# Padding of the routed-token regions moved after the scatters, tile table listing full tiles before partial ones, pad tile placed in the shared arena, separate ones tiles

A Trainium2 kernel in raw Bass, reviewed for correctness before it was run.

## The reference

~~~python
import numpy as np
import jax
import jax.numpy as jnp
def _softmax(x, axis=-1):
    return jax.nn.softmax(x, axis=axis)
def _gelu(x):
    return jax.nn.gelu(x, approximate=True)
def _silu(x):
    return jax.nn.silu(x)
def _sigmoid(x):
    return jax.nn.sigmoid(x)
def _layernorm(x, axis=-1, eps=1e-05):
    m = jnp.mean(x, axis=axis, keepdims=True)
    v = jnp.var(x, axis=axis, keepdims=True)
    return (x - m) / jnp.sqrt(v + eps)
def _scatter_add(tgt, idx, src, axis=0):
    return tgt.at[idx].add(src)
def _segment_sum(src, seg, n):
    return jax.ops.segment_sum(src, seg, n)
kernel_name = 'mk_seq_preln_d1_jaxref_r4_16c52b'
def setup_inputs(seed: int=0):
    np.random.seed(seed)
    _w = jnp.asarray
    def _L0_attn_setup():
        import jax, jax.numpy as jnp
        import numpy as np
        B, N, D = (2, 512, 256)
        H, DH = (16, 64)
        SOFTCLAMP = 50.0
        SCALE = DH ** (-0.5)
        key = jax.random.key(seed)
        ks = jax.random.split(key, 5)
        std = D ** (-0.5)
        return {'x': jax.random.normal(ks[0], (B, N, D), dtype=jnp.float32), 'Wq': jax.random.normal(ks[1], (H * DH, D), dtype=jnp.float32) * std, 'Wk': jax.random.normal(ks[2], (H * DH, D), dtype=jnp.float32) * std, 'Wv': jax.random.normal(ks[3], (H * DH, D), dtype=jnp.float32) * std, 'Wo': jax.random.normal(ks[4], (D, H * DH), dtype=jnp.float32) * std}
    _L0_attn_in = _L0_attn_setup()
    def _L0_ffn_setup():
        import jax, jax.numpy as jnp
        import numpy as np
        D, FF, E, K = (256, 256, 8, 2)
        B, S = (4, 256)
        def _gelu(x):
            return jax.nn.gelu(x, approximate=False)
        key = jax.random.key(seed)
        ks = jax.random.split(key, 12)
        s = 0.02
        return {'x': jax.random.normal(ks[0], (B, S, D), jnp.float32), 'gate_w': jax.random.normal(ks[1], (D, E), jnp.float32) * s, 'gate_b': jnp.zeros((E,), jnp.float32), 'sw1': jax.random.normal(ks[2], (D, FF), jnp.float32) * s, 'sb1': jnp.zeros((FF,), jnp.float32), 'sw2': jax.random.normal(ks[3], (FF, D), jnp.float32) * s, 'sb2': jnp.zeros((D,), jnp.float32), 'w1': jax.random.normal(ks[4], (E, D, FF), jnp.float32) * s, 'b1': jnp.zeros((E, FF), jnp.float32), 'w2': jax.random.normal(ks[5], (E, FF, D), jnp.float32) * s, 'b2': jnp.zeros((E, D), jnp.float32)}
    _L0_ffn_in = _L0_ffn_setup()
    _d = {'L0_attn_x': _L0_attn_in['x'], 'L0_attn_Wq': _L0_attn_in['Wq'], 'L0_attn_Wk': _L0_attn_in['Wk'], 'L0_attn_Wv': _L0_attn_in['Wv'], 'L0_attn_Wo': _L0_attn_in['Wo'], 'L0_ffn_gate_w': _L0_ffn_in['gate_w'], 'L0_ffn_gate_b': _L0_ffn_in['gate_b'], 'L0_ffn_sw1': _L0_ffn_in['sw1'], 'L0_ffn_sb1': _L0_ffn_in['sb1'], 'L0_ffn_sw2': _L0_ffn_in['sw2'], 'L0_ffn_sb2': _L0_ffn_in['sb2'], 'L0_ffn_w1': _L0_ffn_in['w1'], 'L0_ffn_b1': _L0_ffn_in['b1'], 'L0_ffn_w2': _L0_ffn_in['w2'], 'L0_ffn_b2': _L0_ffn_in['b2']}
    _x0 = _d['L0_attn_x']
    _d['L0_attn_x'] = jax.random.normal(jax.random.fold_in(jax.random.key(seed), 1), (16, 512, 256), dtype=_x0.dtype)
    del _x0
    return _d
def reference(L0_attn_x, L0_attn_Wq, L0_attn_Wk, L0_attn_Wv, L0_attn_Wo, L0_ffn_gate_w, L0_ffn_gate_b, L0_ffn_sw1, L0_ffn_sb1, L0_ffn_sw2, L0_ffn_sb2, L0_ffn_w1, L0_ffn_b1, L0_ffn_w2, L0_ffn_b2):
    def _L0_attn_ref(x, Wq, Wk, Wv, Wo):
        import jax, jax.numpy as jnp
        import numpy as np
        B, N, D = (2, 512, 256)
        H, DH = (16, 64)
        SOFTCLAMP = 50.0
        SCALE = DH ** (-0.5)
        b, n, _ = x.shape
        q = jnp.einsum('bnd,fd->bnf', x, Wq).reshape(b, n, H, DH).transpose(0, 2, 1, 3)
        k = jnp.einsum('bnd,fd->bnf', x, Wk).reshape(b, n, H, DH).transpose(0, 2, 1, 3)
        v = jnp.einsum('bnd,fd->bnf', x, Wv).reshape(b, n, H, DH).transpose(0, 2, 1, 3)
        sim = jnp.einsum('bhid,bhjd->bhij', q, k) * SCALE
        sim = SOFTCLAMP * jnp.tanh(sim / SOFTCLAMP)
        causal = jnp.tril(jnp.ones((n, n), dtype=bool))
        sim = jnp.where(causal, sim, jnp.finfo(sim.dtype).min)
        attn = jax.nn.softmax(sim, axis=-1)
        out = jnp.einsum('bhij,bhjd->bhid', attn, v)
        out = out.transpose(0, 2, 1, 3).reshape(b, n, H * DH)
        return jnp.einsum('bnf,df->bnd', out, Wo)
    def _L0_ffn_ref(x, gate_w, gate_b, sw1, sb1, sw2, sb2, w1, b1, w2, b2):
        import jax, jax.numpy as jnp
        import numpy as np
        D, FF, E, K = (256, 256, 8, 2)
        B, S = (4, 256)
        def _gelu(x):
            return jax.nn.gelu(x, approximate=False)
        Bb, Ss, Dm = x.shape
        t = x.reshape(-1, Dm)
        T = t.shape[0]
        shared = _gelu(t @ sw1 + sb1) @ sw2 + sb2
        probs = jax.nn.softmax(t @ gate_w + gate_b, axis=-1)
        topk_p, topk_i = jax.lax.top_k(probs, K)
        combine = jnp.zeros((T, E), t.dtype).at[jnp.arange(T)[:, None], topk_i].set(topk_p)
        h = _gelu(jnp.einsum('td,edf->etf', t, w1) + b1[:, None, :])
        y = jnp.einsum('etf,efd->etd', h, w2) + b2[:, None, :]
        routed = jnp.einsum('te,etd->td', combine, y)
        return (routed + shared).reshape(Bb, Ss, Dm)
    x = L0_attn_x
    x = x + _L0_attn_ref(_layernorm(x, axis=-1), L0_attn_Wq, L0_attn_Wk, L0_attn_Wv, L0_attn_Wo)
    x = x + _L0_ffn_ref(_layernorm(x, axis=-1), L0_ffn_gate_w, L0_ffn_gate_b, L0_ffn_sw1, L0_ffn_sb1, L0_ffn_sw2, L0_ffn_sb2, L0_ffn_w1, L0_ffn_b1, L0_ffn_w2, L0_ffn_b2)
    return x
_drawn_inputs = setup_inputs
def setup_inputs(seed=0):
    import zlib
    import numpy as np
    out = dict(_drawn_inputs(seed))
    spreads = {'L0_ffn_gate_b': (0.0, 0.521),
     'L0_ffn_sb1': (0.0, 0.536),
     'L0_ffn_sb2': (0.0, 0.1),
     'L0_ffn_b1': (0.0, 0.8),
     'L0_ffn_b2': (0.0, 0.332)}
    factors = {'L0_ffn_w1': 4.301, 'L0_ffn_w2': 4.011}
    for name, (base, spread) in spreads.items():
        noise = np.random.default_rng([zlib.crc32(name.encode()), seed]).standard_normal(out[name].shape)
        drawn = base * np.exp(spread * noise) if base else spread * noise
        out[name] = jnp.asarray(drawn.astype(out[name].dtype))
    for name, factor in factors.items():
        out[name] = (out[name] * factor).astype(out[name].dtype)
    return out
~~~

## The kernel before

This version passed the check below.

Parts that the change does not touch are left out, as marked.

~~~python
from contextlib import ExitStack
import concourse.bass as bass
from concourse import mybir
F32 = mybir.dt.float32
F32R = mybir.dt.float32r
I32 = mybir.dt.int32
ALU = mybir.AluOpType
ACT = mybir.ActivationFunctionType
AX = mybir.AxisListType
P = 128
D = 256
DC = D // P
NSEQ, N = 16, 512
NT = N // P
TOKENS = NSEQ * N
H, DH = 16, 64
PAIRS = H // 2
QUAD = 4
QD = P // QUAD
PROBS = 4
HD = H * DH
FF = 256
FC = FF // P
E = 8
K = 2
SOFTCLAMP = 50.0
SCALE = DH ** -0.5
EPS = 1e-5
RSQRT_GUESS = float(0x5F3759DF)
NEWTON = 3
LN_STEPS = 4 + 3 * NEWTON
SCORE_UNITS = [[(0, 0)], [(1, 0), (3, N - P)], [(2, 0)]]
UNIT_COLS = [N, N, N // 2]
REGION = TOKENS + P
IDLE_ROW = E * REGION
ROWS = IDLE_ROW + P
GOES_TO, WEIGHT = (D + 3, 0), (D + 2, 1)
TOKEN, BASE = 2, D + 4
FIRST, SECOND = slice(TOKEN, BASE + D), slice(0, TOKEN + D)
ROW = BASE + D
FIRST_ROW, SECOND_ROW = D + 2 + D, TOKEN + D
NOWHERE = 1 << 20
TILES = TOKENS // P + E - 1
XIN, YOUT, BATCH = 12, 4, 8
def ring_plan():
    def scores(i, p):
        return [("scores", i, p, u) for u in UNIT_ORDER]
    units = [("turn1", 0, 0, 0), ("qk", 0, 0, 0)]
    for i in range(NSEQ):
        for p in range(PAIRS):
            units += scores(i, p)
            if p + 1 < PAIRS:
                units += [("qk", i, p + 1, 0)]
# ... lines 54 to 65 left out
UNIT_ORDER = (2, 0, 1)
V_UNITS = {1: (0, 1, 2), 2: (3,)}
FFN_UNITS = {4: ("turn2",), 5: ("gate", "hidden"), 7: ("pos", "out")}
LATE_UNITS = {5: "logits"}
LAST_UNITS = ["turn2", "gate", "logits", "hidden", "pos", "out"]
RING = ring_plan()
AT = {unit: n for n, unit in enumerate(RING)}
EMPTIED_BY_ACT = ("scores", "v", "hidden")
EMPTIED = []
# ... lines 75 to 77 left out
def block_program(nc, x, wqT, wkT, wvT, woT, gate_w, gate_b_rows, w1s, w1, w2s, w2,
                  b1s_cols, bias_cols, out):
    first = nc.dram_tensor("first", (ROWS, FIRST_ROW), F32).ap()
    second = nc.dram_tensor("second", (ROWS, SECOND_ROW), F32).ap()
    base = nc.dram_tensor("base", (ROWS, D), F32).ap()
    with ExitStack() as ctx:
        def sb(name, shape, dt=F32, stack=ctx):
            return stack.enter_context(nc.sbuf_tensor(name, shape, dt))
        def ps(name, shape):
            return ctx.enter_context(nc.psum_tensor(name, shape, F32))
        def sem(name):
            return ctx.enter_context(nc.semaphore(name))
        GATE = DC * E
# ... lines 91 to 107 left out
                         for name in ("w_k", "w_q", "w_v"))
        w_o = [w[:, :].rearrange("p (k d) -> p k d", k=PAIRS) for w in split["w_o"]]
        w_g = [w[:, 0:GATE + P] for w in split["w_1"]]
        w_1 = [w[:, GATE:].rearrange("p (c f) -> p c f", c=DC) for w in split["w_1"]]
        w_2 = [w[:, :].rearrange("p (c d) -> p c d", c=FC) for w in split["w_2"]]
        sb2_rows = sb("sb2_rows", [P, D], F32R)
        b1s = sb("b1s", [P, FC])
        gate_b = sb("gate_b", [E, 1])
        ident = sb("ident", [P, P])
        ones_r = sb("ones_r", [P, P], F32R)
        ones = ones_r[:, :].bitcast(F32)
        bias_of = [sb(f"bias_of{k}", [P, P], F32R) for k in (1, 2)]
        earlier = sb("earlier", [P, P], F32R)
        lower = sb("lower", [P, E, E])
        token_ids = sb("token_ids", [P, NT], I32)
        tile_no = sb("tile_no", [P, 1])
        region = sb("region", [P, K, E])
        weights_at = sb("weights_at", [P, K, E])
        with ExitStack() as under:
            gelu = sb("gelu", [P, FC, N], F32, under)
# ... lines 128 to 133 left out
        BIAS = E * D // P
# ... lines 135 to 144 left out
        greater = sb("greater", [P, NT, E, E])
        equal = sb("equal", [P, NT, E, E])
        rank = sb("rank", [P, NT, E])
        chosen = sb("chosen", [P, K, NT, E], F32R)
        place = sb("place", [P, K, NT, E])
        taken = sb("taken", [P, K, NT + 1, E])
        totals_of = sb("totals_of", [P, K, NT, E])
        slots = sb("slots", [P, K, NT, 1])
        slot_ids = sb("slot_ids", [P, K, NT], I32)
        tiles_of = sb("tiles_of", [P, K, E])
        starts = sb("starts", [P, K, E])
        ends = sb("ends", [P, K, E])
        before = equal[:, 0:K, :, :]
        mine = sb("mine", [P, K, E])
        found = sb("found", [P, 3, K, E])
        looked_up = sb("looked_up", [P, 3, K, 1])
        table_cols = sb("table_cols", [P, 2, K])
        table = sb("table", [2 * K, P], I32)
        early_at = sb("early_at", [P, E], I32)
        pad_at = sb("pad_at", [P, K, E], I32)
        pad = sb("pad", [P, ROW])
        with ExitStack() as arena:
            x_next = sb("x_next", [P, NT, D], F32, arena)
            x_res = sb("x_res", [P, NT, D], F32, arena)
            xnT = [sb(f"xnT{s}", [P, DC, N], F32R, arena) for s in ("h", "l")]
            v = sb("v", [P, NT, HD], F32, arena)
            kT = sb("kT", [P, 2, N], F32R, arena)
            oT = [sb(f"oT{s}", [P, N], F32R, arena) for s in ("h", "l")]
            weighed = sb("weighed", [P, N], F32, arena)
            probs = [[sb(f"prob{k}{u}", [P, 2, UNIT_COLS[u]], F32, arena) for u in range(3)]
                     for k in reversed(range(PROBS))][::-1]
            key_sum = [sb(f"key_sum{k}", [P, 2, N - P], F32, arena) for k in range(2)]
            norm = sb("norm", [P, N], F32, arena)
            qT = sb("qT", [P, 2, N], F32R, arena)
            q_lo = sb("q_lo", [P, 2, N], F32R, arena)
        with ExitStack() as arena:
            xin = [sb(f"xin{k}", [P, ROW], F32, arena) for k in range(XIN)]
            xinT = [[sb(f"xinT{k}{s}", [P, DC, P], F32R, arena) for s in ("h", "l")] for k in range(2)]
            act_out = [sb(f"act_out{k}", [P, FF], F32, arena) for k in range(2)]
            actT = [[sb(f"actT{k}{s}", [P, FC, P], F32R, arena) for s in ("h", "l")] for k in range(2)]
            y_out = [sb(f"y_out{k}", [P, D], F32, arena) for k in range(YOUT)]
        head_rows = [slice(0, DH), slice(DH, P)]
        earlier_f = norm[:, 0:P]
        ring = [ps(f"ring{k}", [P, 2, N]) for k in range(2)]
        acc = ps("acc", [P, 2, N])
        bank_o = ps("bank_o", [P, N])
        bank_d = ps("bank_d", [P, N])
        acc_tiles = acc[:, :, :].rearrange("p b (t d) -> p b t d", d=D)
        small_loaded = sem("small_loaded")
        hi_split = sem("hi_split")
        lo_split = sem("lo_split")
# ... lines 196 to 225 left out
        h_steps = sem("h_steps")
        slot_steps = sem("slot_steps")
        first_sent = sem("first_sent")
        second_sent = sem("second_sent")
        e_hi = sem("e_hi")
        e_lo = sem("e_lo")
        bias_split = sem("bias_split")
        bias_placed = sem("bias_placed")
        pad_ready = sem("pad_ready")
        early_known = sem("early_known")
        pad_known = sem("pad_known")
        idle_padded = sem("idle_padded")
        later_padded = sem("later_padded")
        table_turned = sem("table_turned")
        cols_ready = sem("cols_ready")
        ones_copied = sem("ones_copied")
        lo_first = sem("lo_first")
        table_steps = sem("table_steps")
        table_ready = sem("table_ready")
# ... lines 245 to 269 left out
            cols("w_2", 0, FC * D, rows(w2s)),
        ]
        loaded = [sem(f"loaded{k}") for k in range(len(loads))]
        parts = [("w_k", 0), ("w_q", 1), ("w_o", 3), ("w_1", 5), ("w_2", 6)]
        x_tiles = x.rearrange("s (t p) d -> s p t d", p=P)
        out_rows = out.rearrange("s n d -> (s n) d")
        def tile_list():
            return [(k, j) for k in range(K) for j in range(TILES)]
        TILE = tile_list()
        EARLY = 2 * NT + 1
        LATER_SPLIT = {2: 2, 3: 3, 4: 4}
        SLOT_STEPS = NT + 5
        block = ctx.enter_context(nc.Block())
        @block.sync
        def _(sp):
            sp.dma_start(x_next[:, :, :], x_tiles[0]).then_inc(xnext_loaded, 16)
            for k, (dst, src) in enumerate(loads):
                sp.dma_start(dst, src).then_inc(loaded[k], 16)
                if k == 3:
                    sp.dma_start(bias_raw[:, :], bias_cols).then_inc(small_loaded, 16)
                    sp.dma_start(b1s[:, :], b1s_cols).then_inc(small_loaded, 16)
                    sp.dma_start(gate_b[:, :], gate_b_rows).then_inc(small_loaded, 16)
            sp.wait_ge(pad_ready, 2)
            sp.dma_start(first[IDLE_ROW:ROWS, :], pad[:, FIRST]).then_inc(idle_padded, 16)
            sp.dma_start(second[IDLE_ROW:ROWS, :], pad[:, SECOND]).then_inc(idle_padded, 16)
            sp.dma_start(base[IDLE_ROW:ROWS, :], pad[:, BASE:]).then_inc(idle_padded, 16)
            sp.wait_ge(bias_split, 2)
            sp.wait_ge(const2_ready, 1)
            for m, part in enumerate(bias_part):
                for k in range(K):
                    sp.dma_start(b_rows[k * QD + m:k * QD + m + 1, :].bitcast(F32),
                                 part[:, k * BIAS:(k + 1) * BIAS].bitcast(F32)).then_inc(bias_placed, 16)
                sp.dma_start(sb2_rows[m:m + 1, :].bitcast(F32),
                             part[:, 2 * BIAS:].bitcast(F32)).then_inc(bias_placed, 16)
            for i in range(NSEQ):
                if i + 1 < NSEQ:
                    sp.wait_ge(ring_full, AT["turn1", i, 0, 0] + 1)
                    sp.dma_start(x_next[:, :, :], x_tiles[i + 1]).then_inc(xnext_loaded, 16)
                if i >= 1:
                    sp.wait_ge(residual_added, i)
                sp.dma_start(x_res[:, :, :], x_tiles[i]).then_inc(xres_loaded, 16)
            def load_experts(k, dst, src):
                for c in range(DC):
                    sp.dma_start(dst[:, c, :].rearrange("p (e f) -> p e f", e=E),
                                 src.rearrange("e (c p) f -> c p e f", p=P)[c]).then_inc(experts_loaded[k], 16)
            def rows_from(where, cells, most=IDLE_ROW):
                return nc.values_load_multi_w_load_instructions(
                    where, engines=(mybir.EngineType.SP,), min_val=0, max_val=most,
                    skip_runtime_bounds_check_because="counts of at most 8192 tokens in a region, or the idle block")[1]
            sp.wait_ge(early_known, 1)
            early_rows = rows_from(early_at[0:1, :], E, IDLE_ROW - EARLY * P)
            for b in range(EARLY):
                for e in range(E):
                    sp.dma_start(first[b * P:, :][bass.ds(early_rows[e], P), :], pad[:, FIRST]).then_inc(padded, 16)
            sp.wait_ge(ring_full, AT["qk", NSEQ - 1, PAIRS - 1, 0] + 1)
            load_experts(0, raw_e1, w1)
            sp.wait_ge(projected, NSEQ * PAIRS)
            load_experts(1, raw_e2, w2)
            sp.wait_ge(pad_known, 1)
            pad_rows = rows_from(pad_at[0:1, :, :].rearrange("p k e -> p (k e)"), K * E)
            sp.wait_ge(first_sent, NSEQ * NT * 16)
            sp.wait_ge(idle_padded, 16 * 3)
            sp.wait_ge(table_ready, 1)
            def load_base(n):
                sp.dma_start(xin[n % XIN][:, BASE:],
                             base[bass.ds(tile_rows[n], P), :]).then_inc(base_loaded[n % XIN], 16)
            LAG = 2
            tile_rows = {}
            for n, (k, j) in enumerate(TILE):
                if j % BATCH == 0:
                    loaded_rows = rows_from(table[k:k + 1, j:j + BATCH], BATCH)
                    tile_rows.update({n + m: row for m, row in enumerate(loaded_rows) if j + m < TILES})
                if n == XIN:
                    for e in range(E):
                        row = pad_rows[E + e]
                        sp.dma_start(second[bass.ds(row, P), :], pad[:, SECOND]).then_inc(later_padded, 16)
                        sp.dma_start(base[bass.ds(row, P), :], pad[:, BASE:]).then_inc(later_padded, 16)
                if n == TILES:
                    sp.wait_ge(second_sent, NSEQ * NT * 16)
                    sp.wait_ge(later_padded, 16 * 2 * E)
                if n >= XIN:
                    sp.wait_ge(sent[(n - XIN) % YOUT], 16 * ((n - XIN) // YOUT + 1))
                at = xin[n % XIN]
                if k == 0:
                    sp.dma_start(at[:, FIRST], first[bass.ds(tile_rows[n], P), :]).then_inc(xin_loaded[n % XIN], 16)
                else:
                    sp.dma_start(at[:, SECOND],
                                 second[bass.ds(tile_rows[n], P), :]).then_inc(xin_loaded[n % XIN], 16)
                if n == TILES + LAG:
                    for m in range(YOUT):
                        sp.wait_ge(sent[m], 16 * len([t for t in range(TILES) if t % YOUT == m]))
                if n >= TILES + LAG:
                    load_base(n - LAG)
            for n in range(len(TILE) - LAG, len(TILE)):
                load_base(n)
            for m in range(YOUT):
                sp.wait_ge(sent[m], 16 * len([t for t in range(len(TILE)) if t % YOUT == m]))
        @block.gpsimd
        def _(pool):
            nc.gpsimd.memset(ident[:, :], 0.0)
            nc.gpsimd.memset(ones, 1.0)
            nc.gpsimd.memset(earlier_f, 1.0)
            def clear_pad():
                nc.gpsimd.memset(pad[:, :], 0.0).then_inc(pad_ready, 1)
            def finish_pad():
                nc.gpsimd.iota(pad[:, GOES_TO[0]:GOES_TO[0] + 1].bitcast(I32), [[0, 1]], base=NOWHERE,
                               channel_multiplier=0)
                nc.gpsimd.iota(pad[:, GOES_TO[1]:GOES_TO[1] + 1].bitcast(I32), [[0, 1]], base=NOWHERE,
                               channel_multiplier=0).then_inc(pad_ready, 1)
            clear_pad()
            nc.gpsimd.memset(lower[:, :, :], 1.0)
            nc.gpsimd.memset(q_lo[:, :, :].bitcast(F32), 0.0)
            nc.gpsimd.memset(sb2_rows[:, :].bitcast(F32), 0.0).then_inc(const_ready, 1)
            pool.wait_ge(const_ready, 1)
            nc.gpsimd.affine_select(out=ident[:, :], in_=ident[:, :], compare_op=ALU.not_equal, fill=1.0,
                                    base=0, pattern=[[-1, P]], channel_multiplier=1).then_inc(const_ready, 1)
# ... lines 386 to 394 left out
            nc.gpsimd.iota(weights_at[:, :, :], [[0, K], [D, E]], base=0, channel_multiplier=0,
                           allow_small_or_imprecise_dtypes=True)
            pool.wait_ge(pad_ready, 1)
            finish_pad()
            nc.gpsimd.memset(b_rows[:, :].bitcast(F32), 0.0)
            for k in range(K):
                nc.gpsimd.memset(bias_of[k][:, :].bitcast(F32), 0.0).then_inc(zeroed, 1)
            pool.wait_ge(zeroed, K)
            for k in range(K):
                nc.gpsimd.memset(bias_of[k][k * QD:(k + 1) * QD, :].bitcast(F32), 1.0).then_inc(zeroed, 1)
            pool.wait_ge(zeroed, 2 * K)
            nc.gpsimd.iota(taken[:, :, 0, :], [[0, K], [REGION, E]], base=0, channel_multiplier=0,
                           allow_small_or_imprecise_dtypes=True).then_inc(const2_ready, 1)
            def send_second(i):
                pool.wait_ge(x2n_ready, i + 1)
                pool.wait_ge(slot_steps, (i + 1) * SLOT_STEPS)
                for t in range(NT):
                    nc.gpsimd.indirect_dma_start(
# ... lines 413 to 415 left out
            def send_first(i):
                pool.wait_ge(slot_steps, (i + 1) * SLOT_STEPS)
                pool.wait_ge(dve_emptied, EMPTIED[AT["out", i, 0, 0]][1])
                for t in range(NT):
                    nc.gpsimd.indirect_dma_start(
# ... lines 421 to 423 left out
            def mask(i, p):
                g = i * PAIRS + p
                for n, u in enumerate(UNIT_ORDER):
                    pool.wait_ge(exp_done, 3 * g + n + 1)
                    for _, at in SCORE_UNITS[u]:
                        diag = probs[p % PROBS][u][:, :, at:at + P]
# ... lines 430 to 433 left out
            def sum_keys(i, p):
# ... lines 435 to 437 left out
                if g >= 2:
                    pool.wait_ge(den_done, g // 2)
                pool.wait_ge(masked, 3 * g + 3)
                nc.gpsimd.tensor_tensor(sums[:, :, :], t0[:, :, P:N], t13[:, :, 0:N - P],
                                        ALU.add).then_inc(sum_steps, 1)
                pool.wait_ge(sum_steps, 3 * g + 1)
                nc.gpsimd.tensor_tensor(sums[:, :, P:], sums[:, :, P:], t2[:, :, :],
                                        ALU.add).then_inc(sum_steps, 1)
                pool.wait_ge(sum_steps, 3 * g + 2)
                nc.gpsimd.tensor_tensor(sums[:, :, 2 * P:], sums[:, :, 2 * P:],
                                        t13[:, :, N - P:], ALU.add).then_inc(sum_steps, 1)
            pool.wait_ge(loaded[2], 16)
            nc.gpsimd.tensor_copy(split["w_v"][0][:, :], raw["w_v"][:, :]).then_inc(v_split, 1)
            pool.wait_ge(v_split, 1)
            nc.gpsimd.tensor_tensor(split["w_v"][1][:, :], raw["w_v"][:, :], split["w_v"][0][:, :].bitcast(F32),
                                    ALU.subtract).then_inc(v_split, 1)
            pool.wait_ge(const_ready, 2)
            pool.wait_ge(v_split, 2)
            for i in range(NSEQ):
                for p in range(PAIRS):
                    mask(i, p)
                    sum_keys(i, p)
                    if p == 1 and i >= 2:
                        send_first(i - 2)
                    if p == 2 and i >= 2:
                        send_second(i - 2)
            pool.wait_ge(padded, 16 * E * EARLY)
            send_first(NSEQ - 2)
            send_second(NSEQ - 2)
            send_first(NSEQ - 1)
            send_second(NSEQ - 1)
            for n, (k, j) in enumerate(TILE):
                pool.wait_ge(y_ready, n + 1)
                goes = xin[n % XIN][:, GOES_TO[k]:GOES_TO[k] + 1].bitcast(I32)
                if k == 0:
                    nc.gpsimd.indirect_dma_start(
                        out=base[:, :], out_offset=bass.IndirectOffsetOnAxis(ap=goes, axis=0),
                        in_=y_out[n % YOUT][:, :], in_offset=None, bounds_check=IDLE_ROW - 1,
                        oob_is_err=False).then_inc(sent[n % YOUT], 16)
# ... lines 477 to 482 left out
        def _(act):
# ... lines 484 to 533 left out
            def exp_gate(i):
                act.wait_ge(dve_emptied, EMPTIED[AT["logits", i, 0, 0]][1])
                nc.scalar.activation(logit[:, :, :], logit[:, :, :], ACT.Exp).then_inc(gate_exp, 1)
            def split_experts(part):
                src = (raw_e1, raw_e2)[part]
                dst = (w_e1, w_e2)[part][0]
                act.wait_ge(experts_loaded[part], 16 * DC)
                for c in range(DC):
                    for half in (slice(0, E * FF // 2), slice(E * FF // 2, E * FF)):
# ... lines 543 to 581 left out
            copy_x2_hi(NSEQ - 1)
            act.wait_ge(projected, NSEQ * PAIRS)
            exp_gate(NSEQ - 1)
            hidden_gelu(NSEQ - 1)
# ... lines 586 to 615 left out
        def _(dve):
            def split_lo(k):
                name, _ = parts[k]
                dve.wait_ge(hi_split, k + 1)
                nc.vector.tensor_tensor(split[name][1][:, :], raw[name][:, :],
                                        split[name][0][:, :].bitcast(F32), ALU.subtract).then_inc(lo_split, 1)
            def split_lo_part(k, part):
                name, _ = parts[k]
                dve.wait_ge(hi_split, k + 1)
# ... lines 625 to 631 left out
            def layernorm_guess(which, i):
# ... lines 633 to 640 left out
                nc.vector.tensor_scalar(b["minus_half"][:, :, :], variance, EPS, -0.5, ALU.add,
                                        ALU.mult).then_inc(done, 1)
                dve.wait_ge(done, steps + 3)
                nc.vector.tensor_scalar(b["rstd"][:, :, :].bitcast(I32), b["var_eps"][:, :, :].bitcast(I32), -0.5,
                                        RSQRT_GUESS, ALU.mult, ALU.add).then_inc(done, 1)
            def layernorm_newton(which, i):
                b, steps, done = ln[which], i * LN_STEPS, ln_steps[which]
                rstd, newton = b["rstd"][:, :, :], b["newton"][:, :, :]
                for k in range(NEWTON):
                    dve.wait_ge(done, steps + (4 + 3 * k))
                    nc.vector.tensor_tensor(newton, rstd, rstd, ALU.mult).then_inc(done, 1)
                    dve.wait_ge(done, steps + (5 + 3 * k))
                    nc.vector.tensor_tensor(newton, newton, b["minus_half"][:, :, :], ALU.mult).then_inc(done, 1)
                    dve.wait_ge(done, steps + (6 + 3 * k))
                    nc.vector.scalar_tensor_tensor(rstd, newton, 1.5, rstd, ALU.add, ALU.mult).then_inc(done, 1)
            def layernorm_apply(which, i, dst, src, ready):
                b = ln[which]
# ... lines 658 to 662 left out
            def empty_turned1(i):
                slot = ring[AT["turn1", i, 0, 0] % 2]
                dve.wait_ge(xn_hi, i + 1)
                nc.vector.tensor_tensor(xnT[1][:, :, :], slot[:, :, :], xnT[0][:, :, :].bitcast(F32),
                                        ALU.subtract).then_inc(dve_emptied, 1)
            def empty_turned2(i):
                slot = ring[AT["turn2", i, 0, 0] % 2]
                dve.wait_ge(x2_hi, i + 1)
                nc.vector.tensor_tensor(x2T[1][:, :, :], slot[:, :, :], x2T[0][:, :, :].bitcast(F32),
                                        ALU.subtract).then_inc(dve_emptied, 1)
            def empty_qk(i, p):
                slot, done = ring[AT["qk", i, p, 0] % 2], 3 * (i * PAIRS + p)
# ... lines 675 to 690 left out
            def weigh_values(i, c, inverted_before=False):
# ... lines 692 to 697 left out
                if g >= 1:
                    dve.wait_ge(o_steps, 3 * g)
                nc.vector.tensor_tensor(weighed[:, :], bank_o[:, :], norm[:, :], ALU.mult).then_inc(o_steps, 1)
            def split_values(i, c):
                g = i * PAIRS + c
                dve.wait_ge(o_steps, 3 * g + 1)
                if g >= 1:
                    dve.wait_ge(projected, g)
                nc.vector.tensor_copy(oT[0][:, :], weighed[:, :]).then_inc(o_steps, 1)
                dve.wait_ge(o_steps, 3 * g + 2)
                nc.vector.tensor_tensor(oT[1][:, :], weighed[:, :], oT[0][:, :].bitcast(F32),
                                        ALU.subtract).then_inc(o_steps, 1)
            stream = row[:, :, BASE:]
            def add_attention(i):
                dve.wait_ge(xres_loaded, 16 * (i + 1))
                dve.wait_ge(projected, (i + 1) * PAIRS)
                if i >= 1:
                    dve.wait_ge(first_sent, i * NT * 16)
# ... lines 716 to 725 left out
            def empty_gate(i):
                n = AT["gate", i, 0, 0]
                dve.wait_ge(ring_full, n + 1)
                nc.vector.tensor_scalar(gateT[:, :], ring[n % 2][0:E, 0, :], gate_b[:, :], None,
                                        ALU.add).then_inc(dve_emptied, 1)
            def split_hidden(i):
                dve.wait_ge(act_emptied, EMPTIED[AT["hidden", i, 0, 0]][0])
                nc.vector.tensor_copy(hT[0][:, :, :], gelu[:, :, :]).then_inc(h_steps, 1)
                dve.wait_ge(h_steps, 2 * i + 1)
                nc.vector.tensor_tensor(hT[1][:, :, :], gelu[:, :, :], hT[0][:, :, :].bitcast(F32),
                                        ALU.subtract).then_inc(h_steps, 1)
            GATE_STEPS = 8
            def empty_logits(i):
                n = AT["logits", i, 0, 0]
                gates = ring[n % 2][:, 0, 0:NT * E].rearrange("p (t e) -> p t e", t=NT)
                dve.wait_ge(ring_full, n + 1)
                nc.vector.tensor_reduce(norm1[:, :, :], gates, AX.X, ALU.max).then_inc(gate_steps, 1)
                dve.wait_ge(gate_steps, i * GATE_STEPS + 1)
                nc.vector.tensor_tensor(logit[:, :, :], gates, norm1[:, :, :].to_broadcast([P, NT, E]),
                                        ALU.subtract).then_inc(dve_emptied, 1)
            def choose(i):
                step = [1]
                def then(ins):
                    step[0] += 1
                    ins.then_inc(gate_steps, 1)
# ... lines 751 to 778 left out
            def place_tokens(i):
                step = [0]
                def then(ins):
                    step[0] += 1
                    ins.then_inc(slot_steps, 1)
                    dve.wait_ge(slot_steps, i * SLOT_STEPS + step[0])
                dve.wait_ge(dve_emptied, EMPTIED[AT["pos", i, 0, 0]][1])
                for t in range(NT):
                    then(nc.vector.tensor_tensor(taken[:, :, t + 1, :], taken[:, :, t, :], totals_of[:, :, t, :],
                                                 ALU.add))
                then(nc.vector.tensor_tensor(place[:, :, :, :], place[:, :, :, :], taken[:, :, 0:NT, :], ALU.add))
                nc.vector.tensor_copy(taken[:, :, 0, :], taken[:, :, NT, :])
                if i + 3 == NSEQ:
                    nc.vector.tensor_copy(early_at[:, :], taken[:, 0, NT, :]).then_inc(early_known, 1)
                if i + 1 == NSEQ:
                    nc.vector.tensor_copy(pad_at[:, :, :], taken[:, :, NT, :]).then_inc(pad_known, 1)
                then(nc.vector.tensor_tensor(place[:, :, :, :], place[:, :, :, :],
                                             chosen[:, :, :, :].bitcast(F32), ALU.mult))
                then(nc.vector.tensor_reduce(slots[:, :, :, :], place[:, :, :, :], AX.X, ALU.add))
                if i >= 1:
                    dve.wait_ge(second_sent, i * NT * 16)
                nc.vector.tensor_copy(slot_ids[:, :, :], slots[:, :, :, 0])
                nc.vector.tensor_copy(row[:, :, GOES_TO[0]:GOES_TO[0] + 1].bitcast(I32), slots[:, 1, :, :])
# ... lines 802 to 824 left out
            empty_qk(0, 0)
            for k in range(2):
                split_lo_part(k, slice(P, HD)).then_inc(lo_split, 1)
            dve.wait_ge(small_loaded, 16 * 3)
            nc.vector.tensor_copy(bias_part[0][:, :], bias_raw[:, :]).then_inc(bias_split, 1)
            dve.wait_ge(bias_split, 1)
            nc.vector.tensor_tensor(bias_part[1][:, :], bias_raw[:, :], bias_part[0][:, :].bitcast(F32),
                                    ALU.subtract).then_inc(bias_split, 1)
            dve.wait_ge(const2_ready, 1)
            nc.vector.tensor_copy(earlier[:, :], earlier_f).then_inc(ones_copied, 1)
            for i in range(NSEQ):
                for p in range(PAIRS):
                    chunk = (i, p - 3) if p >= 3 else (i - 1, p + 5)
                    if p == 2 or chunk[0] < 0:
                        chunk = None
                    if i >= 1 and p == 6:
                        empty_logits(i - 1)
                    if chunk is not None:
                        weigh_values(*chunk)
                    if p == 0 and i >= 2:
                        place_tokens(i - 2)
                    if p == 1 and i >= 1:
                        split_values(*chunk)
                    if p == 2 and i >= 1:
                        split_values(i - 1, PAIRS - 1)
                    if p == 3 and i >= 1:
                        layernorm_guess(2, i - 1)
# ... lines 852 to 886 left out
            def split_experts_lo(k, pieces):
                src, dst = (raw_e1, raw_e2)[k], (w_e1, w_e2)[k]
                for n in pieces:
                    c, half = n // 2, slice(n % 2 * E * FF // 2, (n % 2 + 1) * E * FF // 2)
                    dve.wait_ge(e_hi, 4 * k + n + 1)
                    nc.vector.tensor_tensor(dst[1][:, c, half], src[:, c, half],
                                            dst[0][:, c, half].bitcast(F32), ALU.subtract).then_inc(e_lo, 1)
            last_i = NSEQ - 1
            weigh_values(last_i, PAIRS - 3)
# ... lines 896 to 909 left out
            split_hidden(last_i)
            empty_pos(last_i)
            place_tokens(last_i)
            add_shared(last_i)
            step = [0]
            def then(ins):
                step[0] += 1
                ins.then_inc(table_steps, 1)
                dve.wait_ge(table_steps, step[0])
            waiting = taken[:, :, 0, :]
            then(nc.vector.tensor_tensor(tiles_of[:, :, :], waiting, region[:, :, :], ALU.subtract))
            then(nc.vector.tensor_scalar(tiles_of[:, :, :], tiles_of[:, :, :], 1.0 / P,
                                         (P - 1.0) / P - 0.5 + 0.5 / P, ALU.mult, ALU.add))
            then(nc.vector.tensor_scalar(tiles_of[:, :, :], tiles_of[:, :, :], 2.0 ** 23, None, ALU.add))
            then(nc.vector.tensor_scalar(tiles_of[:, :, :], tiles_of[:, :, :], 2.0 ** 23, None, ALU.subtract))
            shape = [P, K, E, E]
            then(nc.vector.tensor_tensor(before, lower[:, None, :, :].to_broadcast(shape),
                                         tiles_of[:, :, None, :].to_broadcast(shape), ALU.mult))
            then(nc.vector.tensor_reduce(starts[:, :, :, None], before, AX.X, ALU.add))
            then(nc.vector.tensor_tensor(ends[:, :, :], starts[:, :, :], tiles_of[:, :, :], ALU.add))
            nc.vector.tensor_scalar(mine[:, :, :], ends[:, :, :], tile_no[:, :], None, ALU.is_le)
            then(nc.vector.tensor_scalar(found[:, 2, :, :], starts[:, :, :], tile_no[:, :], None, ALU.is_le))
            nc.vector.tensor_scalar(starts[:, :, :], starts[:, :, :], -float(P), -float(IDLE_ROW), ALU.mult,
                                    ALU.add)
            then(nc.vector.tensor_tensor(found[:, 2, :, :], found[:, 2, :, :], mine[:, :, :], ALU.subtract))
            then(nc.vector.tensor_tensor(starts[:, :, :], starts[:, :, :], region[:, :, :], ALU.add))
            nc.vector.tensor_tensor(found[:, 0, :, :], found[:, 2, :, :], starts[:, :, :], ALU.mult)
            then(nc.vector.tensor_tensor(found[:, 1, :, :], found[:, 2, :, :], weights_at[:, :, :], ALU.mult))
            then(nc.vector.tensor_reduce(looked_up[:, :, :, :], found[:, :, :, :], AX.X, ALU.add))
            nc.vector.tensor_copy(table_cols[:, 1, :], looked_up[:, 1, :, 0])
            then(nc.vector.tensor_scalar(looked_up[:, 2, :, :], looked_up[:, 2, :, :], tile_no[:, :], float(P),
                                         ALU.mult, ALU.mult))
            then(nc.vector.tensor_tensor(looked_up[:, 0, :, :], looked_up[:, 0, :, :], looked_up[:, 2, :, :],
                                         ALU.add))
            nc.vector.tensor_scalar(table_cols[:, 0, :], looked_up[:, 0, :, 0], float(IDLE_ROW), None,
                                    ALU.add).then_inc(cols_ready, 1)
            dve.wait_ge(table_turned, 1)
            nc.vector.tensor_copy(table[:, :], bank_o[0:2 * K, 0:P]).then_inc(table_ready, 1)
            split_experts_lo(0, range(3, 4))
            split_experts_lo(1, range(4))
            def in_low(n):
                dve.wait_ge(in_hi, n + 1)
                bank = (bank_o, bank_d)[n % 2]
                nc.vector.tensor_tensor(xinT[n % 2][1][:, :, :], bank[:, 0:D].rearrange("p (c t) -> p c t", c=DC),
                                        xinT[n % 2][0][:, :, :].bitcast(F32), ALU.subtract).then_inc(in_lo, 1)
            def act_low(n):
                dve.wait_ge(act_hi, n + 1)
                nc.vector.tensor_tensor(actT[n % 2][1][:, :, :],
                                        ring[1][:, n % 2, 0:FF].rearrange("p (c t) -> p c t", c=FC),
                                        actT[n % 2][0][:, :, :].bitcast(F32), ALU.subtract).then_inc(act_lo, 1)
            def weigh(n):
                k, j = TILE[n]
# ... lines 962 to 967 left out
                nc.vector.scalar_tensor_tensor(y_out[n % YOUT][:, :], acc[:, n % 2, 0:D],
                                               tokens[:, WEIGHT[k]:WEIGHT[k] + 1], tokens[:, BASE:], ALU.mult, ALU.add).then_inc(y_ready, 1)
            count = len(TILE)
            in_low(0)
# ... lines 972 to 980 left out
        def _(pe):
# ... lines 982 to 1100 left out
            def project_out(i, p):
# ... lines 1102 to 1105 left out
                token_product(acc_tiles, [oT], [[w[:, p, :] for w in w_o]], p == 0, p == PAIRS - 1,
                              (o_steps, 3 * g + 3)).then_inc(projected, 1)
            def turn2(i):
                slot = slot_for("turn2", i, 0, 0)
# ... lines 1110 to 1150 left out
            MIDDLE = {4: turn2, 5: gate, 7: shared_out}
            LATE = {5: (hidden, turn_logits)}
# ... lines 1153 to 1280 left out
_OUT = "out_dram"
def kernel(L0_attn_x, L0_attn_Wq, L0_attn_Wk, L0_attn_Wv, L0_attn_Wo, L0_ffn_gate_w, L0_ffn_gate_b,
# ... lines 1283 to 1306 left out
    args = [nc.dram_tensor(f"in_{k}", a.shape, mybir.dt.from_np(a.dtype), kind="ExternalInput").ap()
            for k, a in arrays.items()]
    out = nc.dram_tensor(_OUT, (NSEQ, N, D), F32, kind="ExternalOutput").ap()
# ... lines 1310 to 1313 left out
~~~

## The change

The version drops the 72 early padding writes into `first`. The tile table now lists every full tile of a choice before any partial tile. The first `FULL` = 57 tiles then need no padding, so eight padding writes can go out while those tiles run. The pad tile moves into the second arena: it serves the idle block at the start and is rebuilt once attention no longer needs those bytes. The fp32 ones and their fp32r copy become two tiles.

~~~diff
--- before.py
+++ after.py
@@ -40,8 +40,9 @@
 ROW = BASE + D
 FIRST_ROW, SECOND_ROW = D + 2 + D, TOKEN + D
 NOWHERE = 1 << 20
 TILES = TOKENS // P + E - 1
+FULL = TOKENS // P - E + 1
 XIN, YOUT, BATCH = 12, 4, 8
 def ring_plan():
     def scores(i, p):
         return [("scores", i, p, u) for u in UNIT_ORDER]
@@ -113,10 +114,10 @@
         sb2_rows = sb("sb2_rows", [P, D], F32R)
         b1s = sb("b1s", [P, FC])
         gate_b = sb("gate_b", [E, 1])
         ident = sb("ident", [P, P])
+        ones = sb("ones", [P, P])
         ones_r = sb("ones_r", [P, P], F32R)
-        ones = ones_r[:, :].bitcast(F32)
         bias_of = [sb(f"bias_of{k}", [P, P], F32R) for k in (1, 2)]
         earlier = sb("earlier", [P, P], F32R)
         lower = sb("lower", [P, E, E])
         token_ids = sb("token_ids", [P, NT], I32)
@@ -150,20 +151,19 @@
         taken = sb("taken", [P, K, NT + 1, E])
         totals_of = sb("totals_of", [P, K, NT, E])
         slots = sb("slots", [P, K, NT, 1])
         slot_ids = sb("slot_ids", [P, K, NT], I32)
-        tiles_of = sb("tiles_of", [P, K, E])
-        starts = sb("starts", [P, K, E])
-        ends = sb("ends", [P, K, E])
-        before = equal[:, 0:K, :, :]
-        mine = sb("mine", [P, K, E])
-        found = sb("found", [P, 3, K, E])
+        waiting = sb("waiting", [P, K, E])
+        tiles_of = sb("tiles_of", [P, K, 2, E])
+        starts = sb("starts", [P, K, 2, E])
+        ends = sb("ends", [P, K, 2, E])
+        before = equal[:, 0:2 * K, :, :]
+        mine = sb("mine", [P, K, 2, E])
+        found = sb("found", [P, 3, K, 2, E])
         looked_up = sb("looked_up", [P, 3, K, 1])
         table_cols = sb("table_cols", [P, 2, K])
         table = sb("table", [2 * K, P], I32)
-        early_at = sb("early_at", [P, E], I32)
         pad_at = sb("pad_at", [P, K, E], I32)
-        pad = sb("pad", [P, ROW])
         with ExitStack() as arena:
             x_next = sb("x_next", [P, NT, D], F32, arena)
             x_res = sb("x_res", [P, NT, D], F32, arena)
             xnT = [sb(f"xnT{s}", [P, DC, N], F32R, arena) for s in ("h", "l")]
@@ -182,8 +182,9 @@
             xinT = [[sb(f"xinT{k}{s}", [P, DC, P], F32R, arena) for s in ("h", "l")] for k in range(2)]
             act_out = [sb(f"act_out{k}", [P, FF], F32, arena) for k in range(2)]
             actT = [[sb(f"actT{k}{s}", [P, FC, P], F32R, arena) for s in ("h", "l")] for k in range(2)]
             y_out = [sb(f"y_out{k}", [P, D], F32, arena) for k in range(YOUT)]
+            pad = sb("pad", [P, ROW], F32, arena)
         head_rows = [slice(0, DH), slice(DH, P)]
         earlier_f = norm[:, 0:P]
         ring = [ps(f"ring{k}", [P, 2, N]) for k in range(2)]
         acc = ps("acc", [P, 2, N])
@@ -231,9 +232,8 @@
         e_lo = sem("e_lo")
         bias_split = sem("bias_split")
         bias_placed = sem("bias_placed")
         pad_ready = sem("pad_ready")
-        early_known = sem("early_known")
         pad_known = sem("pad_known")
         idle_padded = sem("idle_padded")
         later_padded = sem("later_padded")
         table_turned = sem("table_turned")
@@ -275,9 +275,8 @@
         out_rows = out.rearrange("s n d -> (s n) d")
         def tile_list():
             return [(k, j) for k in range(K) for j in range(TILES)]
         TILE = tile_list()
-        EARLY = 2 * NT + 1
         LATER_SPLIT = {2: 2, 3: 3, 4: 4}
         SLOT_STEPS = NT + 5
         block = ctx.enter_context(nc.Block())
         @block.sync
@@ -311,22 +310,18 @@
             def load_experts(k, dst, src):
                 for c in range(DC):
                     sp.dma_start(dst[:, c, :].rearrange("p (e f) -> p e f", e=E),
                                  src.rearrange("e (c p) f -> c p e f", p=P)[c]).then_inc(experts_loaded[k], 16)
-            def rows_from(where, cells, most=IDLE_ROW):
+            def rows_from(where, cells):
                 return nc.values_load_multi_w_load_instructions(
-                    where, engines=(mybir.EngineType.SP,), min_val=0, max_val=most,
+                    where, engines=(mybir.EngineType.SP,), min_val=0, max_val=IDLE_ROW,
                     skip_runtime_bounds_check_because="counts of at most 8192 tokens in a region, or the idle block")[1]
-            sp.wait_ge(early_known, 1)
-            early_rows = rows_from(early_at[0:1, :], E, IDLE_ROW - EARLY * P)
-            for b in range(EARLY):
-                for e in range(E):
-                    sp.dma_start(first[b * P:, :][bass.ds(early_rows[e], P), :], pad[:, FIRST]).then_inc(padded, 16)
             sp.wait_ge(ring_full, AT["qk", NSEQ - 1, PAIRS - 1, 0] + 1)
             load_experts(0, raw_e1, w1)
             sp.wait_ge(projected, NSEQ * PAIRS)
             load_experts(1, raw_e2, w2)
             sp.wait_ge(pad_known, 1)
+            sp.wait_ge(pad_ready, 4)
             pad_rows = rows_from(pad_at[0:1, :, :].rearrange("p k e -> p (k e)"), K * E)
             sp.wait_ge(first_sent, NSEQ * NT * 16)
             sp.wait_ge(idle_padded, 16 * 3)
             sp.wait_ge(table_ready, 1)
@@ -339,8 +334,12 @@
                 if j % BATCH == 0:
                     loaded_rows = rows_from(table[k:k + 1, j:j + BATCH], BATCH)
                     tile_rows.update({n + m: row for m, row in enumerate(loaded_rows) if j + m < TILES})
                 if n == XIN:
+                    for e in range(E):
+                        sp.dma_start(first[bass.ds(pad_rows[e], P), :], pad[:, FIRST]).then_inc(padded, 16)
+                if n == FULL:
+                    sp.wait_ge(padded, 16 * E)
                     for e in range(E):
                         row = pad_rows[E + e]
                         sp.dma_start(second[bass.ds(row, P), :], pad[:, SECOND]).then_inc(later_padded, 16)
                         sp.dma_start(base[bass.ds(row, P), :], pad[:, BASE:]).then_inc(later_padded, 16)
@@ -366,9 +365,9 @@
                 sp.wait_ge(sent[m], 16 * len([t for t in range(len(TILE)) if t % YOUT == m]))
         @block.gpsimd
         def _(pool):
             nc.gpsimd.memset(ident[:, :], 0.0)
-            nc.gpsimd.memset(ones, 1.0)
+            nc.gpsimd.memset(ones[:, :], 1.0)
             nc.gpsimd.memset(earlier_f, 1.0)
             def clear_pad():
                 nc.gpsimd.memset(pad[:, :], 0.0).then_inc(pad_ready, 1)
             def finish_pad():
@@ -460,11 +459,14 @@
                     if p == 1 and i >= 2:
                         send_first(i - 2)
                     if p == 2 and i >= 2:
                         send_second(i - 2)
-            pool.wait_ge(padded, 16 * E * EARLY)
             send_first(NSEQ - 2)
             send_second(NSEQ - 2)
+            pool.wait_ge(projected, NSEQ * PAIRS)
+            clear_pad()
+            pool.wait_ge(pad_ready, 3)
+            finish_pad()
             send_first(NSEQ - 1)
             send_second(NSEQ - 1)
             for n, (k, j) in enumerate(TILE):
                 pool.wait_ge(y_ready, n + 1)
@@ -787,10 +789,8 @@
                     then(nc.vector.tensor_tensor(taken[:, :, t + 1, :], taken[:, :, t, :], totals_of[:, :, t, :],
                                                  ALU.add))
                 then(nc.vector.tensor_tensor(place[:, :, :, :], place[:, :, :, :], taken[:, :, 0:NT, :], ALU.add))
                 nc.vector.tensor_copy(taken[:, :, 0, :], taken[:, :, NT, :])
-                if i + 3 == NSEQ:
-                    nc.vector.tensor_copy(early_at[:, :], taken[:, 0, NT, :]).then_inc(early_known, 1)
                 if i + 1 == NSEQ:
                     nc.vector.tensor_copy(pad_at[:, :, :], taken[:, :, NT, :]).then_inc(pad_known, 1)
                 then(nc.vector.tensor_tensor(place[:, :, :, :], place[:, :, :, :],
                                              chosen[:, :, :, :].bitcast(F32), ALU.mult))
@@ -830,16 +830,19 @@
             dve.wait_ge(bias_split, 1)
             nc.vector.tensor_tensor(bias_part[1][:, :], bias_raw[:, :], bias_part[0][:, :].bitcast(F32),
                                     ALU.subtract).then_inc(bias_split, 1)
             dve.wait_ge(const2_ready, 1)
+            nc.vector.tensor_copy(ones_r[:, :], ones[:, :])
             nc.vector.tensor_copy(earlier[:, :], earlier_f).then_inc(ones_copied, 1)
             for i in range(NSEQ):
                 for p in range(PAIRS):
                     chunk = (i, p - 3) if p >= 3 else (i - 1, p + 5)
                     if p == 2 or chunk[0] < 0:
                         chunk = None
                     if i >= 1 and p == 6:
                         empty_logits(i - 1)
+                    if i == 0 and p == 3:
+                        dve.wait_ge(idle_padded, 16 * 3)
                     if chunk is not None:
                         weigh_values(*chunk)
                     if p == 0 and i >= 2:
                         place_tokens(i - 2)
@@ -915,28 +918,40 @@
             def then(ins):
                 step[0] += 1
                 ins.then_inc(table_steps, 1)
                 dve.wait_ge(table_steps, step[0])
-            waiting = taken[:, :, 0, :]
-            then(nc.vector.tensor_tensor(tiles_of[:, :, :], waiting, region[:, :, :], ALU.subtract))
-            then(nc.vector.tensor_scalar(tiles_of[:, :, :], tiles_of[:, :, :], 1.0 / P,
-                                         (P - 1.0) / P - 0.5 + 0.5 / P, ALU.mult, ALU.add))
-            then(nc.vector.tensor_scalar(tiles_of[:, :, :], tiles_of[:, :, :], 2.0 ** 23, None, ALU.add))
-            then(nc.vector.tensor_scalar(tiles_of[:, :, :], tiles_of[:, :, :], 2.0 ** 23, None, ALU.subtract))
-            shape = [P, K, E, E]
-            then(nc.vector.tensor_tensor(before, lower[:, None, :, :].to_broadcast(shape),
-                                         tiles_of[:, :, None, :].to_broadcast(shape), ALU.mult))
-            then(nc.vector.tensor_reduce(starts[:, :, :, None], before, AX.X, ALU.add))
-            then(nc.vector.tensor_tensor(ends[:, :, :], starts[:, :, :], tiles_of[:, :, :], ALU.add))
-            nc.vector.tensor_scalar(mine[:, :, :], ends[:, :, :], tile_no[:, :], None, ALU.is_le)
-            then(nc.vector.tensor_scalar(found[:, 2, :, :], starts[:, :, :], tile_no[:, :], None, ALU.is_le))
-            nc.vector.tensor_scalar(starts[:, :, :], starts[:, :, :], -float(P), -float(IDLE_ROW), ALU.mult,
+            full, part = (tiles_of[:, :, m, :] for m in range(2))
+            groups = [P, K * 2, E, E]
+            then(nc.vector.tensor_tensor(waiting[:, :, :], taken[:, :, 0, :], region[:, :, :], ALU.subtract))
+            nc.vector.tensor_scalar(full, waiting[:, :, :], 1.0 / P, -0.5 + 0.5 / P, ALU.mult, ALU.add)
+            then(nc.vector.tensor_scalar(part, waiting[:, :, :], 1.0 / P, (P - 1.0) / P - 0.5 + 0.5 / P,
+                                         ALU.mult, ALU.add))
+            then(nc.vector.tensor_scalar(tiles_of[:, :, :, :], tiles_of[:, :, :, :], 1.5 * 2.0 ** 23, None, ALU.add))
+            then(nc.vector.tensor_scalar(tiles_of[:, :, :, :], tiles_of[:, :, :, :], 1.5 * 2.0 ** 23, None, ALU.subtract))
+            then(nc.vector.tensor_tensor(part, part, full, ALU.subtract))
+            then(nc.vector.tensor_tensor(before, lower[:, None, :, :].to_broadcast(groups),
+                                         tiles_of[:, :, :, :].rearrange("p k m e -> p (k m) e")[:, :, None, :]
+                                         .to_broadcast(groups), ALU.mult))
+            then(nc.vector.tensor_reduce(starts[:, :, :, :].rearrange("p k m e -> p (k m) e")[:, :, :, None], before,
+                                         AX.X, ALU.add))
+            then(nc.vector.tensor_tensor(ends[:, :, :, :], starts[:, :, :, :], tiles_of[:, :, :, :], ALU.add))
+            all_full = ends[:, :, 0, E - 1:E].to_broadcast([P, K, E])
+            nc.vector.tensor_tensor(starts[:, :, 1, :], starts[:, :, 1, :], all_full, ALU.add)
+            then(nc.vector.tensor_tensor(ends[:, :, 1, :], ends[:, :, 1, :], all_full, ALU.add))
+            nc.vector.tensor_scalar(mine[:, :, :, :], ends[:, :, :, :], tile_no[:, :], None, ALU.is_le)
+            then(nc.vector.tensor_scalar(found[:, 2, :, :, :], starts[:, :, :, :], tile_no[:, :], None, ALU.is_le))
+            nc.vector.tensor_scalar(starts[:, :, :, :], starts[:, :, :, :], -float(P), -float(IDLE_ROW), ALU.mult,
                                     ALU.add)
-            then(nc.vector.tensor_tensor(found[:, 2, :, :], found[:, 2, :, :], mine[:, :, :], ALU.subtract))
-            then(nc.vector.tensor_tensor(starts[:, :, :], starts[:, :, :], region[:, :, :], ALU.add))
-            nc.vector.tensor_tensor(found[:, 0, :, :], found[:, 2, :, :], starts[:, :, :], ALU.mult)
-            then(nc.vector.tensor_tensor(found[:, 1, :, :], found[:, 2, :, :], weights_at[:, :, :], ALU.mult))
-            then(nc.vector.tensor_reduce(looked_up[:, :, :, :], found[:, :, :, :], AX.X, ALU.add))
+            then(nc.vector.tensor_tensor(found[:, 2, :, :, :], found[:, 2, :, :, :], mine[:, :, :, :], ALU.subtract))
+            then(nc.vector.tensor_tensor(starts[:, :, :, :], starts[:, :, :, :],
+                                         region[:, :, None, :].to_broadcast([P, K, 2, E]), ALU.add))
+            then(nc.vector.scalar_tensor_tensor(starts[:, :, 1, :], full, float(P), starts[:, :, 1, :], ALU.mult,
+                                                ALU.add))
+            nc.vector.tensor_tensor(found[:, 0, :, :, :], found[:, 2, :, :, :], starts[:, :, :, :], ALU.mult)
+            then(nc.vector.tensor_tensor(found[:, 1, :, :, :], found[:, 2, :, :, :],
+                                         weights_at[:, :, None, :].to_broadcast([P, K, 2, E]), ALU.mult))
+            then(nc.vector.tensor_reduce(looked_up[:, :, :, :], found[:, :, :, :, :].rearrange("p n k m e -> p n k (m e)"),
+                                         AX.X, ALU.add))
             nc.vector.tensor_copy(table_cols[:, 1, :], looked_up[:, 1, :, 0])
             then(nc.vector.tensor_scalar(looked_up[:, 2, :, :], looked_up[:, 2, :, :], tile_no[:, :], float(P),
                                          ALU.mult, ALU.mult))
             then(nc.vector.tensor_tensor(looked_up[:, 0, :, :], looked_up[:, 0, :, :], looked_up[:, 2, :, :],
~~~

## The check

The check is the build for the chip, then a run in the instruction-level simulator with its race detector on. The run must end, and the outputs must be finite and agree with the reference within bounds. The ways it can end:

A. it passes
B. a data race: two accesses to the same memory (SBUF, PSUM or DRAM) that nothing orders, a PSUM bank conflict among them
C. a semaphore race: a wait that different increments can meet, or an increment or clear that is not ordered with a wait and can change what the wait sees
D. deadlock or hang: instructions wait on each other for ever, whether the build finds the cycle, the simulator stops, or the run times out
E. NaN or inf turns up in an output or on the way
F. wrong values: finite, but they differ from the reference by more than the check allows
G. a read of memory that was never written or still holds another tile's data, or an access out of bounds
H. the build refuses the kernel: no space, an operand or instruction that the hardware rules do not allow, or a check of the builder such as low-precision accumulation
I. the chip stops the program with an error

## The review, before the run

**Pad tile over arena bytes.** In bytes per partition, the second arena is xin 24768, xinT 4096, act_out 2048, actT 4096 and y_out 4096. `pad` therefore covers roughly 39,300 to 41,400. In the first arena, oT[1] covers 38912 to 40960 and `weighed` 40960 to 43008, so only these two overlap `pad`.
- First life: Pool writes it, SP waits `pad_ready` 2 and sends three idle blocks. DVE runs `dve.wait_ge(idle_padded, 16 * 3)` at (0, 3), before the first `weigh_values`. For i = 0 and p < 3 the chunk is None, so nothing touches `weighed` or `oT` earlier.
- Second life: Pool runs `pool.wait_ge(projected, NSEQ * PAIRS)` before `clear_pad()`. `projected` follows the PE reads of `oT`. PE waited on `o_steps` 3g+3, which follows the DVE reads of `weighed`. Safe.

**pad_ready.** It counts 1, 2, then 3, 4, all from Pool. The third increment lies behind `projected`, which lies behind DVE's `idle_padded` wait and so behind SP's wait for 2. No wait can be met by the wrong increment.

**Deadlock.** Pool blocks on `projected` only after `send_first(14)` and `send_second(14)`. `add_attention(15)` needs `first_sent` 15·64 and `place_tokens(15)` needs `second_sent` 15·64, so both are already covered. All masks and key sums were issued earlier. SP's wait for `pad_ready` 4 needs only Pool after `projected`. No cycle.

**Removed waits.** SP no longer waits on `early_known` before loading experts. It has already waited on `residual_added` 15 for the last x_res load. That comes after `add_attention(14)`, which needs the last chunk of sequence 14 and so follows `place_tokens(13)` on DVE. No ordering edge is lost. Pool's old `padded` wait guarded padding that no longer exists.

**Padding of `first`.** SP waits for all of `first_sent` before the tile loop. For one choice the remainders sum to a multiple of 128 and to at most 8·127 = 1016, hence at most 896. At least 64 − 7 = 57 tiles are full, which equals `FULL`. Tiles 0 to 56 read rows below each count, while padding writes [count, count + 128). These rows are disjoint and stay inside REGION = 8320. Tile 57 waits `padded` 16·8, matching eight DMAs. `second` and `base` padding still completes before n = TILES. Unsynchronised writes to disjoint run-time rows already occur in the passing version.

**Table arithmetic.** The floor offset −0.496 sends remainder 0 to q − 0.496 and remainder 127 to q + 0.496, and both round to q. A zero count gives −0.496. The constant 1.5·2^23 keeps the sum where fp32 spacing is 1, so the result is 0; plain 2^23 would leave −0.5. `part` is ceiling minus floor. Partial starts and ends are shifted by `ends[:, :, 0, E-1]`. The row is region + P·(j − start), plus P·full for the partial group. Unmatched tiles fall back to IDLE_ROW. All integers stay far below 2^24.

**Shapes.** `before` takes `equal[:, 0:4]`, and NT = 4. Every DVE operand keeps at most three free dimensions, as before. The (k m) and (m e) merges are contiguous.

**DVE ordering in the table.** Each unsignalled instruction is followed by a signalled one before its result is read, for example full/part, starts/ends, mine/found, and found 0/1. Writes within such pairs touch disjoint bytes.

**ones and ones_r.** The DVE copy precedes the signalled `earlier` copy. The Pool write of `ones` precedes `const2_ready`. PE uses of `ones_r` with `chosen` or in `shared_out` wait on later DVE results anyway, since DVE completes in order.

**Space and registers.** About 2 KiB of pad leaves the fixed area and roughly 1 KiB of small tiles enters it. The second arena stays far below the first, which is about 98 KiB. Sixteen pad rows plus a batch of eight are live on SP, a little more than before.

The least trusted place is the hidden PE code that uses `ones`, which is now a tensor handle instead of an access pattern. Next is the `pad` alias, which depends on stack-like allocation.

A 86%, B 5%, C 1%, D 2%, E 1%, F 2%, G 1%, H 2%, I 0%.
Forecast: A

## The result

The version passed the check.

## An earlier try

An earlier version of this change read memory that it had not written, or went out of bounds:

~~~text
OOBError: RegAP byte_offset=4279177216 out of bounds for memref first with byte size max_offset=137110528
~~~

From that version to this one:

~~~diff
--- before.py
+++ after.py
@@ -919,20 +919,20 @@
                 step[0] += 1
                 ins.then_inc(table_steps, 1)
                 dve.wait_ge(table_steps, step[0])
             full, part = (tiles_of[:, :, m, :] for m in range(2))
             groups = [P, K * 2, E, E]
             then(nc.vector.tensor_tensor(waiting[:, :, :], taken[:, :, 0, :], region[:, :, :], ALU.subtract))
             nc.vector.tensor_scalar(full, waiting[:, :, :], 1.0 / P, -0.5 + 0.5 / P, ALU.mult, ALU.add)
             then(nc.vector.tensor_scalar(part, waiting[:, :, :], 1.0 / P, (P - 1.0) / P - 0.5 + 0.5 / P,
                                          ALU.mult, ALU.add))
-            then(nc.vector.tensor_scalar(tiles_of[:, :, :, :], tiles_of[:, :, :, :], 2.0 ** 23, None, ALU.add))
-            then(nc.vector.tensor_scalar(tiles_of[:, :, :, :], tiles_of[:, :, :, :], 2.0 ** 23, None, ALU.subtract))
+            then(nc.vector.tensor_scalar(tiles_of[:, :, :, :], tiles_of[:, :, :, :], 1.5 * 2.0 ** 23, None, ALU.add))
+            then(nc.vector.tensor_scalar(tiles_of[:, :, :, :], tiles_of[:, :, :, :], 1.5 * 2.0 ** 23, None, ALU.subtract))
             then(nc.vector.tensor_tensor(part, part, full, ALU.subtract))
             then(nc.vector.tensor_tensor(before, lower[:, None, :, :].to_broadcast(groups),
                                          tiles_of[:, :, :, :].rearrange("p k m e -> p (k m) e")[:, :, None, :]
                                          .to_broadcast(groups), ALU.mult))
             then(nc.vector.tensor_reduce(starts[:, :, :, :].rearrange("p k m e -> p (k m) e")[:, :, :, None], before,
                                          AX.X, ALU.add))
             then(nc.vector.tensor_tensor(ends[:, :, :, :], starts[:, :, :, :], tiles_of[:, :, :, :], ALU.add))
             all_full = ends[:, :, 0, E - 1:E].to_broadcast([P, K, E])
             nc.vector.tensor_tensor(starts[:, :, 1, :], starts[:, :, 1, :], all_full, ALU.add)
~~~

## Which parts matter

Each of these was run through the same check:

- the change without its part at lines 834 to 938 (from `nc.vector.tensor_copy(earlier[:, :], earlier_f).then_inc(ones_copied, `) of the kernel before: was refused by the build ("AssertionError: tensor_tensor free size mismatch: AP[0] has 32 elements per partition, AP[1] has 16 elements per partition /   line 1310, in kernel: block_program(nc, *args, out) /   line 617, in block_program: @block.vector")

## Why

**Floor arithmetic: the place that decided it.** The new table computes a floor as well as a ceiling. The floor line is `nc.vector.tensor_scalar(full, waiting[:, :, :], 1.0 / P, -0.5 + 0.5 / P, ALU.mult, ALU.add)`, whose offset is -0.49609375. For a count below 64 the value is negative.

Adding plain 2^23 then lands just under 2^23, where fp32 spacing is 0.5. Any count below 32 comes back as -0.5 instead of 0. The old ceiling offset was +0.49609375, so its sum never fell below 2^23 and plain 2^23 was sound there. With `1.5 * 2.0 ** 23` both signs stay where spacing is 1.

The earlier try differed only in that constant, on two lines, and stopped with `RegAP byte_offset=4279177216`. That is 2^32 - 15790080, and 15790080 = 7680 · 2056, where 2056 is the byte length of a row of `first`. The row was therefore -7680.

Groups of length -0.5 can produce such a row. The groups tile one line, so the sum of `found` at a tile stays 0 or 1. A negative group whose start is a half, however, contributes -1 at one tile, beside +1 from each neighbour that holds that tile. With expert 7's full group negative, the row at that tile is region 6 minus region 7 plus region 0, plus P times the full tiles of experts 6 and 0. Five such tiles give -8320 + 640 = -7680. This arrangement fits the number but was not run.

**Padding after the scatters.** SP waits `sp.wait_ge(first_sent, NSEQ * NT * 16)` before the tile loop. Remainders per choice sum to a multiple of 128 and to at most 1016, hence at most 896, so at least 57 tiles are full and `FULL` is 57. Full tiles read rows below the count; padding writes from the count up. Tile 57 follows `sp.wait_ge(padded, 16 * E)`, which matches eight DMAs of 16. A `FULL` one larger could let a partial tile read unpadded rows for some inputs (not run).

**Shared bytes of `pad`.** By allocation order, `pad` covers roughly 39,300 to 41,400 of the arena, across oT[1] and `weighed`. Its first life ends with `dve.wait_ge(idle_padded, 16 * 3)` at i = 0, p = 3, before the first `weigh_values`. Its second begins after `pool.wait_ge(projected, NSEQ * PAIRS)`, which follows the last PE reads of oT. Dropping either wait could let a DMA, or Pool, race with attention tiles (not run).

**Progress.** In Pool's code order, `send_first(NSEQ - 2)` and `send_second(NSEQ - 2)` come before the wait on `projected`; the rebuild and the sends of sequence 15 follow. DVE's last sequence needs only earlier sends, so it can finish without what Pool holds back. SP's wait for `pad_ready` 4 needs only Pool's rebuild.

**What the runs leave open.** The run with lines 834 to 938 reverted was refused because old 16-element operands met the 32-element `tiles_of`. It shows that the shapes and the table code go together. Because it never ran, it says nothing about the `idle_padded` wait or the `ones_r` copy in the same span. Whether the race detector distinguishes run-time rows is not shown.

## On a chip

The rounding trick needs the vector engine to round each fp32 add to nearest before the subtract; the Trainium skill's "VectorE: DVE Perf Modes" gives fp32 compute but does not state the rounding mode. That the padding writes into `first` need no order against the loads of tiles before 57 rests on disjoint run-time rows, which follows from the code's arithmetic; no chip run is shown.

## The review in hindsight

The forecast was right. The deciding step was the table check: "The constant 1.5·2^23 keeps the sum where fp32 spacing is 1, so the result is 0; plain 2^23 would leave −0.5." The earlier try failed on exactly that constant.

The step was enough for the code as written. Its contrast with plain 2^23 was narrower than it could have been: it named only a zero count, while every count below 32 gives -0.5 there. It also did not follow the half-tile into the prefix sums and the row, which is where an out-of-range address appears.

The count of 57 full tiles, the two lives of `pad` and the order of Pool's sends before the `projected` wait were each closed with a line or a number, and the pass agrees with them. For the unsynchronised run-time rows the review leaned partly on the earlier version having passed, though it also gave the disjointness argument.

## What to carry to other kernels

When a rounding trick that adds a large constant is reused with a new offset, check the sign of the smallest input: plain 2^23 leaves a spacing of 0.5 under a small negative value, while 1.5·2^23 keeps a spacing of 1 for both signs at magnitudes below 2^22. Work the smallest counts through to the address they form, because half a tile in a prefix sum can become a negative row, which fits the error of the earlier try. When a wait is replaced by an argument that rows are disjoint, prove the bound for every input, as the 57 full tiles can be proved from the remainders.
